# A change to a kernel

A Trainium2 kernel in raw Bass. Each change is traced through the code before it is run; then its result is given, and at the end why.

## The inputs

From the reference program:

~~~python
kernel_name = 'mk_conv_preact_d4_conv_nchw256_r4_36ddb8'
~~~

The reference program's inputs, by name, type and shape:

~~~text
x: float32 [32, 64, 56, 56]
L0_conv_W1: float32 [64, 64, 3, 3]
L0_conv_b1: float32 [64]
L0_conv_g1: float32 [64]
L0_conv_bb1: float32 [64]
L0_conv_W2: float32 [64, 64, 3, 3]
L0_conv_b2: float32 [64]
L0_conv_g2: float32 [64]
L0_conv_bb2: float32 [64]
L1_conv_bn1_g: float32 [64]
L1_conv_bn1_b: float32 [64]
L1_conv_bn1_m: float32 [64]
L1_conv_bn1_v: float32 [64]
L1_conv_conv1_w: float32 [64, 64, 3, 3]
L1_conv_bn2_g: float32 [64]
L1_conv_bn2_b: float32 [64]
L1_conv_bn2_m: float32 [64]
L1_conv_bn2_v: float32 [64]
L1_conv_conv2_w: float32 [64, 64, 3, 3]
L1_conv_threshold: float32 [1]
L2_conv_w1: float32 [32, 32, 3, 3]
L2_conv_w2: float32 [32, 32, 3, 3]
L2_conv_g1: float32 [32]
L2_conv_b1: float32 [32]
L2_conv_g2: float32 [64]
L2_conv_b2: float32 [64]
L2_conv_g3: float32 [32]
L2_conv_b3: float32 [32]
L3_conv_offset_w: float32 [18, 64, 3, 3]
L3_conv_deform_w: float32 [64, 64, 3, 3]
~~~

## The kernel

This version passes the check below. Parts that the changes do not touch are left out, as marked.

~~~python
from contextlib import ExitStack
import numpy as np
import concourse.bass as bass
from concourse import mybir
F32 = mybir.dt.float32
BF16 = mybir.dt.bfloat16
U32 = mybir.dt.uint32
ALU = mybir.AluOpType
ACT = mybir.ActivationFunctionType
AX_X = mybir.AxisListType.X
B, C, H, W = 32, 64, 56, 56
P = 128
HW = H * W
PAIRS = B // 2
ROWS = 8
CH = ROWS * W
NCH = H // ROWS
PW = W + 2
PADDED = (H + 2) * PW
TAPS = 9
# ... lines 21 to 28 left out
TY, TX = H + 2, W + 3
ENTRY = 2 * C
IMAGE_ENTRIES = TY * TX
TABLE_IMAGES = 4
PX_TILES = 2 * HW // P
SLOTS = 7
# ... lines 35 to 40 left out
def need(eng, sem, value):
    if not (isinstance(value, int) and value <= 0):
        eng.wait_ge(sem, value)
# ... lines 44 to 49 left out
        self.eng, self.sem, self.base, self.n, self.steps = eng, sem, turn * steps, 0, steps
# ... lines 51 to 56 left out
SC = 196
RC = 2 * SC
NR = HW // RC
# ... lines 60 to 64 left out
SCH = CH // 2
NS = HW // SCH
SUMS = 2 * NS
PART_ROWS = 64 + SUMS
# ... lines 69 to 90 left out
        mm = pe.matmul(ps[32 * q:32 * q + 32, bank, at:at + SC], select[:, k, :], source[:, c * SC:(c + 1) * SC],
                       start=(k == 0), stop=(k == ROUNDS - 1))
# ... lines 93 to 95 left out
        mm = pe.matmul(ps[:, bank, h * SC:(h + 1) * SC], ones[:, 2 * d + h, :], parts[:, :], start=True, stop=True)
# ... lines 97 to 105 left out
def chunk(j):
    return slice(j * CH, (j + 1) * CH)
def channel_sums(pe, out, select, source):
    for j in range(NS):
        mm = pe.matmul(out, select[:, j, :], source[:, j * SCH:(j + 1) * SCH], start=(j == 0), stop=(j == NS - 1))
# ... lines 111 to 113 left out
        mm = pe.matmul(out[:, h * SCH:(h + 1) * SCH], ones[:, 2 * j + h, :], parts[:, :], start=True, stop=True)
    return mm
def inner(pad):
    return pad.rearrange("p (y x) -> p y x", x=PW)[:, 1:H + 1, 1:W + 1]
def inner_rows(pad, j):
    return pad.rearrange("p (y x) -> p y x", x=PW)[:, 1 + ROWS * j:1 + ROWS * (j + 1), 1:W + 1]
def window(pad, j, tap):
    dy, dx = divmod(tap, 3)
    return pad.rearrange("p (y x) -> p y x", x=PW)[:, ROWS * j + dy:ROWS * (j + 1) + dy, dx:dx + W]
# ... lines 123 to 127 left out
def rows_of(ap):
    return ap.rearrange("p (y x) -> p y x", x=W)
class Kept:
    pass
class Scope:
    def __init__(self, nc, stack, prefix):
        self.nc, self.stack, self.prefix, self.sems = nc, stack, prefix, []
# ... lines 135 to 138 left out
    def sb(self, name, shape, dtype=F32):
        return self.stack.enter_context(self.nc.sbuf_tensor(self.prefix + name, shape, dtype))
    def ps(self, name, shape, dtype=F32):
        return self.stack.enter_context(self.nc.psum_tensor(self.prefix + name, shape, dtype))
    def sem(self, name):
        self.sems.append(self.nc.alloc_semaphore(self.prefix + name))
        return self.sems[-1]
# ... lines 146 to 156 left out
        spread = s.sb("spread", [PART_ROWS, NS * P])
        quad_ones = s.sb("quad_ones", [P, SLICES * P])
        max_one = s.sb("max_one", [1, 1])
        ps = s.ps("ps", [P, 8, 512])
# ... lines 161 to 278 left out
def l0_conv_phase(nc, k, first):
    weights = k.w01 if first else k.w02
# ... lines 281 to 283 left out
    with ExitStack() as stack:
# ... lines 285 to 295 left out
        parts_a, parts_b, high, middle = (s.sb(n, [P, SC], BF16) for n in ("parts_a", "parts_b", "high", "middle"))
        st = s.sb("st", [P, 6 * NCH])
        vstat = s.sb("vstat", [P, 6 * NR * PAIRS])
        mv = s.sb("mv", [P, 2])
        gm = s.sb("gm", [P, 8])
        zeros = s.sb("zeros", [TY, TX * ENTRY // 4]) if first else None
        ps = s.ps("ps", [P, 8, 512])
        CONV, SUM_A, SUM_B, SPREAD = (0, 1, 2, 3), 4, 5, (6, 7)
# ... lines 304 to 311 left out
        conv_done, u_ready, sums_b, fb_v, fb_a, factor_b, spread_b, out_ready, stats, stored = (
            s.sem(n) for n in ("conv_done", "u_ready", "sums_b", "fb_v", "fb_a", "factor_b", "spread_b",
                               "out_ready", "stats", "stored"))
        end_v, end_a, end_pe, last_factor = (s.sem(n) for n in ("end_v", "end_a", "end_pe", "last_factor"))
        blank, filled, passed = (s.sem(n) for n in ("blank", "filled", "passed"))
# ... lines 317 to 377 left out
                def normalise(n):
                    if first:
                        act.wait_ge(g_ready, 2 * n + 2)
                    else:
                        act.wait_ge(x_in, 16 * n + 16)
                    need(act, v_written, n * NR)
                    act.activation(tile[:, :], xt[:, :], ACT.Identity if first else ACT.Relu,
                                   bias=shift, scale=scale).then_inc(tile_ready, 1)
                    need(act, sums_a, n)
                    act.activation(square[:, :], xt[:, :], ACT.Square, bias=shift, scale=scale).then_inc(sq_ready, 1)
# ... lines 388 to 674 left out
def mixed_phase(nc, k):
    with ExitStack() as stack:
# ... lines 677 to 685 left out
        middle = s.sb("middle", [SUMS, SCH], BF16)
# ... lines 687 to 694 left out
        ps = s.ps("ps", [P, 8, 512])
        CONV, SUM, SPREAD, SMALL = (0, 1), (2, 3, 7), (4, 5), 6
        CONV2 = CONV + SUM + CONV
        N = NCH
# ... lines 699 to 725 left out
        with nc.Block() as block:
# ... lines 727 to 865 left out
            def _(pe):
# ... lines 867 to 923 left out
                def b_conv2(i, chunks):
                    w = k.q2[:, :].rearrange("p (t o) -> p t o", t=TAPS)
                    for j in chunks:
# ... lines 927 to 933 left out
                        for tap in range(TAPS):
                            mm = pe.matmul(ps[:, CONV2[j], 0:CH], w[:, tap, :], window(a2pad[:, :], j, tap),
# ... lines 936 to 942 left out
                def c_conv(i, chunks):
                    parts = [w[:, :].rearrange("p (t o) -> p t o", t=TAPS) for w in k.s1]
                    pe.wait_ge(signed, i + 1)
                    for j in chunks:
# ... lines 947 to 950 left out
                        for n in range(3 * TAPS):
                            mm = pe.matmul(ps[:, CONV[j % 2], 0:CH], parts[n % 3][:, n // 3, :],
# ... lines 953 to 966 left out
            def _(dve):
# ... lines 968 to 977 left out
                def a_start(i):
                    need(dve, sqx, i)
                    src = k.gn0[:, 2 * i:2 * i + 2] if isinstance(i, int) else k.gn0[:, bass.ds(i * 2, 2)]
# ... lines 981 to 1047 left out
                def a_x1(i):
# ... lines 1049 to 1052 left out
                    for j in range(N):
                        dve.wait_ge(x1_ready, i * N + (j + 1))
                        ins = dve.bn_stats(st1[:, 6 * j:6 * j + 6], x1t[:, chunk(j)])
# ... lines 1056 to 1100 left out
                def moments(i, j):
                    at = i * (6 * N) + 6 * j
# ... lines 1103 to 1162 left out
def sign_conv_phase(nc, k):
    with ExitStack() as stack:
# ... lines 1165 to 1171 left out
        gm = s.sb("gm", [P, 8])
        ps = s.ps("ps", [P, 8, 512])
        N, SMALL = NCH, 6
        x2_in, l_in, z_ready, x3_stored = ([s.sem(f"{n}{b}") for b in range(2)]
# ... lines 1176 to 1179 left out
        end_v, end_a, end_pe = s.sem("end_v"), s.sem("end_a"), s.sem("end_pe")
        def turns(eng, step):
# ... lines 1182 to 1184 left out
        def pipeline(eng, order):
            def step(m, b, ahead):
# ... lines 1187 to 1195 left out
        with nc.Block() as block:
            @block.sync
            def _(sp):
                def loads(m, b):
                    row = sp.snap(m * (2 * P) + b * P)
                    sp.wait_ge(x3_ready, m * 2 - (2 - b) + 1)
                    sp.dma_start(x2t[b][:, :], k.x2[bass.ds(row, P), :]).then_inc(x2_in[b], 16)
                    sp.dma_start(lt[b][:, :], k.l1[bass.ds(row, P), :]).then_inc(l_in[b], 16)
# ... lines 1204 to 1211 left out
            def _(pool):
                for pad in spad:
                    pool.memset(pad[:, :], 0.0).then_inc(bordered, 1)
                def store(m, b):
                    pool.wait_ge(x3_ready, m * 2 + (b + 1))
                    for img in range(2):
                        for g in range(2):
                            for h in range(2):
                                at = img * C + 32 * g + 16 * h
                                dst = k.x3s[bass.ds(m * 4 + (2 * b + img), 1), :, 2 * g + h, :].rearrange(
                                    "a i n -> (a i) n")
                                pool.dma_start(dst, x3[b][at:at + 16, :]).then_inc(x3_stored[b], 16)
                    pool.wait_ge(l2_ready, m * (2 * N) + (b + 1) * N)
                    for img in range(2):
                        for odd in range(2):
                            dst = k.l2[bass.ds(m * 4 + (2 * b + img), 1), odd, :, :].rearrange("a c n -> (a c) n")
                            at = 64 * odd + 32 * img
                            pool.dma_start(dst, l2[at:at + 32, :]).then_inc(l2_stored, 16)
                turns(pool, store)
                for b in range(2):
                    pool.wait_ge(x3_stored[b], 8 * 16 * PAIRS // 2)
            @block.scalar
            def _(act):
                act.wait_ge(bordered, 2)
                def affine(m, b):
# ... lines 1237 to 1239 left out
                    act.activation(zt[b][:, :], x2t[b][:, :], ACT.Identity, bias=co[:, 2 * b + 1:2 * b + 2],
                                   scale=co[:, 2 * b:2 * b + 1]).then_inc(z_ready[b], 1)
                def sign(m, b):
                    act.wait_ge(x3_ready, m * 2 + (b + 1))
                    need(act, conv, m * (2 * N) + (b - 1) * N)
                    act.activation(inner(spad[b][:, :]), rows_of(x3[b][:, :]), ACT.Sign).then_inc(signed, 1)
                def evacuate(chunks):
                    def part(m, b):
                        for j in chunks:
# ... lines 1249 to 1251 left out
                            act.activation(uc[:, n % 2, :], ps[:, n % 2, 0:SCH], ACT.Copy).then_inc(uc_ready, 1)
# ... lines 1253 to 1256 left out
                act.activation(gm[:, 5:6], gm[:, 4:5], ACT.Sqrt, bias=k.eps[:, :]).then_inc(end_a, 1)
            @block.tensor
            def _(pe):
                parts = [w[:, :].rearrange("p (t o) -> p t o", t=PAIR_TAPS) for w in k.s2]
                def step(m, b):
                    pe.wait_ge(signed, m * 2 + (b + 1))
                    for j in range(N):
                        n = b * N + j
                        need(pe, uc_ready, m * (2 * N) + (0 if n < 2 else n - 1))
                        for t in range(3 * PAIR_TAPS):
                            mm = pe.matmul(ps[:, n % 2, 0:SCH], parts[t % 3][:, t // 3, :],
                                           every_other_row(spad[b][:, :], j, t // 3),
                                           start=(t == 0), stop=(t == 3 * PAIR_TAPS - 1))
                        mm.then_inc(conv, 1)
                turns(pe, step)
                pe.wait_ge(end_v, 2)
                pe.matmul(ps[:, SMALL, 0:3], k.p4[:, :], st[:, 0:3], start=True, stop=True).then_inc(end_pe, 1)
            @block.vector
            def _(dve):
# ... lines 1276 to 1283 left out
                def normalise(m, b):
                    dve.wait_ge(z_ready[b], m + 1)
                    dve.wait_ge(l_in[b], m * 16 + 16)
                    need(dve, x3_stored[b], m * (8 * 16))
                    need(dve, signed, m * 2)
                    dve.scalar_tensor_tensor(x3[b][:, :], lt[b][:, :], k.bn3[:, 1:2], zt[b][:, :],
                                             ALU.mult, ALU.add).then_inc(x3_ready, 1)
# ... lines 1291 to 1320 left out
                c.then(dve.tensor_tensor(k.bn4[:, 0:1], k.prm[:, 19:20], gm[:, 6:7], ALU.mult))
                c.then(dve.tensor_tensor(gm[:, 7:8], gm[:, 0:1], k.bn4[:, 0:1], ALU.mult))
                c.then(dve.tensor_tensor(k.bn4[:, 1:2], k.prm[:, 20:21], gm[:, 7:8], ALU.subtract))
                c.end()
def deform_phase(nc, io, k):
# ... lines 1326 to 1339 stand in the diff
        s = Scope(nc, stack, "e_")
        g = s.sb("g", [P, SLOTS, TAPS * CORNERS])
# ... lines 1342 to 1363 stand in the diff
                               "st_s", "mm_s", "gn_s", "sd_s", "pad_ready"))
# ... lines 1365 to 1372 stand in the diff
        x3_back, stored = s.sem("x3_back"), s.sem("stored")
# ... lines 1374 to 1379 stand in the diff
                for dst, name in ((base, "c_base"), (index_base, "c_index"), (w_off, "w3_off"), (w_def, "w3_def")):
                    sp.dma_start(dst[:, :], io[name]).then_inc(const_in, 16)
                def prepare(n):
                    row = n * P if isinstance(n, int) else sp.snap(n * P)
                    img = n * 2 if isinstance(n, int) else sp.snap(n * 2)
                    if not isinstance(n, int):
                        pause(sp, step, n * STEPS, passed)
                        pause(sp, x3_stored, n * 16, passed)
                        pause(sp, pad_ready, n, passed)
                        pause(sp, x3_used, n - 1, passed)
                    sp.dma_start(x3t[:, :], k.x2[bass.ds(row, P), :]).then_inc(x2_in, 16)
                    for b in range(2):
                        sp.dma_start(tmp[b * C:b * C + 32, :].rearrange("c (q n) -> c q n", q=2),
                                     k.l2[bass.ds(img + b, 1), :, :, :].rearrange("a q c n -> (a c) q n")
                                     ).then_inc(l4_in, 16)
                    row = n * P if isinstance(n, int) else sp.snap(n * P)
                    sp.wait_ge(x3_step, n * 5 + 4)
                    sp.dma_start(tmp[:, :], k.x3s_rows[bass.ds(row, P), :]).then_inc(s_in, 16)
# ... lines 1398 to 1407 stand in the diff
                    row = p * P if isinstance(p, int) else sp.snap(p * P)
                    pause(sp, step, PAIRS * STEPS if last else p * STEPS + 2 * STEPS, passed)
                    pause(sp, x3_stored, 16 * PAIRS if last else p * 16 + 32, passed)
                    pause(sp, pad_ready, PAIRS if last else p + 2, passed)
                    if last:
                        sp.wait_ge(x3_used, p)
                    sp.dma_start(x3t[:, :], k.x3[bass.ds(row, P), :]).then_inc(x3_back, 16)
                    row = p * P if isinstance(p, int) else sp.snap(p * P)
                    sp.wait_ge(x3_used, p + 1)
                    sp.dma_start(io["out"][bass.ds(row, P), :], big[:, :]).then_inc(stored, 16)
# ... lines 1418 to 1424 left out
            def _(pool):
                pool.memset(pad[:, :], 0.0).then_inc(cleared, 1)
                pool.memset(rt[:, :], 0.0).then_inc(cleared, 1)
                table = k.table.rearrange("b y x c -> (b y x c)").rearrange("(n c) -> n c", c=CORNERS)
                def gather(slot):
                    for tap in range(TAPS):
                        pool.indirect_dma_start(
                            out=g[:, slot, tap * CORNERS:(tap + 1) * CORNERS], out_offset=None, in_=table,
                            in_offset=bass.IndirectOffsetOnAxis(ap=index_slots[:, slot, tap:tap + 1], axis=1),
                        ).then_inc(gathered[slot], 16)
                for slot in range(SLOTS):
                    pool.wait_ge(index_ready, slot + 1)
# ... lines 1437 to 1508 stand in the diff
                pair(PAIRS - 1, PAIRS - 2, None)
                finish(PAIRS - 1)
# ... lines 1511 to 1546 stand in the diff
                            if lo < hi:
                                rows = slice(32 * b, 32 * b + 2 * TAPS)
                                to = b * HW + lo - t * P
                                mm = pe.matmul(ps[to:to + hi - lo, PREP[half], col * 2 * TAPS:(col + 1) * 2 * TAPS],
# ... lines 1551 to 1591 stand in the diff
                pair(PAIRS - 1, None)
            @block.vector
            def _(dve):
                by_tap = lambda buffer, width: buffer.rearrange("p (n w) -> p n w", w=width)
                dve.memset(table_half[:, :], 0.0).then_inc(half_ready, 1)
# ... lines 1597 to 1613 left out
                def statistics(n):
                    dve.wait_ge(x3_step, n * 5 + 5)
                    for j in range(N):
                        ins = dve.bn_stats(st[:, 6 * j:6 * j + 6], x3t[:, chunk(j)])
                    ins.then_inc(st_s, 1)
                    pause(dve, st_s, n * 2 + 1, passed)
                    dve.bn_aggr(mv[:, :], st[:, :]).then_inc(st_s, 1)
                def moments(n):
                    c = Chain(dve, gn_s, n, 4)
                    dve.wait_ge(mm_s, n + 1)
                    c.then(dve.tensor_copy(gm[:, 0:3], ps[:, SMALL, 0:3]))
                    c.then(dve.scalar_tensor_tensor(gm[:, 4:5], gm[:, 2:3], gm[:, 2:3], gm[:, 1:2], ALU.mult, ALU.add))
                def scale(n):
                    c = Chain(dve, gn_s, n, 4)
                    c.n = 2
                    dve.wait_ge(sd_s, n + 1)
                    c.then(dve.reciprocal(gm[:, 6:7], gm[:, 5:6]))
                    dve.scalar_tensor_tensor(gm[:, 7:8], gm[:, 0:1], -1.0, gm[:, 6:7], ALU.mult,
                                             ALU.mult).then_inc(gn_s, 1)
                def positions(n, part):
# ... lines 1634 to 1636 left out
                    w4 = by_tap(w_next[:, :], 4)
                    if part == 0:
                        for half, (lo, hi) in enumerate(((0, 25), (25, PX_TILES))):
                            cols = slice(lo * 2 * TAPS, hi * 2 * TAPS)
                            dve.wait_ge(off_turned, n * 2 + (half + 1))
# ... lines 1642 to 1664 left out
                def hand_over(n):
# ... lines 1666 to 1670 left out
                    else:
                        dve.tensor_copy(index_now[:, K3:K3 + GK], index_next[:, 0:GK]).then_inc(switched, 1)
                        pause(dve, switched, n * 3, passed)
                def between(n, at_tile):
                    if at_tile == X3_AT:
                        x3_parts(n)
                    elif at_tile == X3_SUM_AT:
                        x3_sum(n)
                    elif at_tile == STATS_AT:
                        statistics(n)
                    elif at_tile == MOMENTS_AT:
                        moments(n)
                    elif at_tile == SCALE_AT:
                        scale(n)
                    elif POSITIONS_AT <= at_tile < POSITIONS_AT + STEPS // 2:
# ... lines 1686 to 1691 stand in the diff
                        dve.wait_ge(out_ready, p * len(BLOCKS) + len(BLOCKS))
                        for j in range(N):
                            ins = dve.bn_stats(sty[:, 6 * j:6 * j + 6], big[:, chunk(j)])
                        ins.then_inc(final_v, 1)
                        pause(dve, final_v, p * 3 + 1, passed)
                        c.n = 1
                        c.then(dve.bn_aggr(fin[:, 0:2], sty[:, :]))
                    elif part == 1:
                        dve.wait_ge(final_a, p * 2 + 1)
                        c.n = 2
                        c.then(dve.tensor_tensor(fin[:, 3:4], fin[:, 0:1], fin[:, 2:3], ALU.add))
                    else:
                        dve.wait_ge(final_a, p * 2 + 2)
# ... lines 1705 to 1751 stand in the diff
                        if behind is not None and FINISH_AT <= at_tile < FINISH_AT + 3:
                            finish(behind, at_tile - FINISH_AT)
                        if ahead is not None:
                            between(ahead, at_tile)
# ... lines 1756 to 1778 left out
        k.pg, k.pd, k.ident = (s.sb(n, [P, P]) for n in ("pg", "pd", "ident"))
        k.eps, k.bn4 = s.sb("eps", [P, 1]), s.sb("bn4", [P, 2])
# ... lines 1781 to 1806 left out
def layouts(inputs):
# ... lines 1808 to 1820 left out
    def taps_first(w):
        return np.ascontiguousarray(w.reshape(w.shape[0], w.shape[1], TAPS).transpose(1, 2, 0))
# ... lines 1823 to 1828 left out
    rows = a["L1_conv_conv1_w"].reshape(C, TAPS * C)
# ... lines 1830 to 1837 left out
            for i in range(32):
                full[inputs_at[32 * (o // 16) + i], :, outputs_at[o]] = t[i, :, o]
        out[f"w2{n}"] = twice(full) if n == 1 else both_rows(full)
    off = np.zeros((2, C, TAPS, C), np.float32)
# ... lines 1842 to 1850 stand in the diff
        if name == "L1_conv_threshold":
            prm[:, :, n] = v[0]
        elif name in ("L2_conv_g1", "L2_conv_b1"):
            prm[:, place[:32], n] = v
        elif name in ("L2_conv_g2", "L2_conv_b2"):
            prm[:, place, n] = v
        elif name in ("L2_conv_g3", "L2_conv_b3"):
# ... lines 1858 to 1862 left out
    img, c = p // C, p % C
# ... lines 1864 to 1867 left out
    spread = np.zeros((PART_ROWS, NS * P), np.float32)
# ... lines 1869 to 1874 left out
    for n in range(ROUNDS):
        for m in range(3):
            quad_sel[p, n, 8 * m + 2 * n + img] = 1.0
        for q in range(QUADS):
            for h in range(2):
                rows = (quad == q) & (part < 3) & (row == 2 * n + h)
# ... lines 1881 to 1885 left out
    group = same & (c[:, None] // 2 == c[None, :] // 2)
# ... lines 1887 to 1893 left out
    for at in range(0, P, 32):
# ... lines 1895 to 1900 left out
    tap = np.arange(TAPS)[None, None, :]
# ... lines 1902 to 1920 left out
~~~

## The check

Each version is built for the chip and then run in the instruction-level simulator with its race detector on. The run must end, and the outputs must be finite and agree with the reference within bounds. A version can fail by a data race, a semaphore race, a deadlock, NaN or inf, wrong values, a read of memory that it has not written, or a refusal by the build. The simulator fills memory that was never written with NaN and refuses most reads of bytes that still belong to an earlier tile.

## Change 1, to the kernel above

~~~diff
--- before.py
+++ after.py
@@ -1326,14 +1326,13 @@
     K3 = PX_TILES * TAPS
     GK = SLOTS * TAPS
     N = NCH
-    BATCHES = tuple((lo, lo + 3) for lo in range(0, TAPS, 3))
-    BOUNDS = (0, 7, 13, 19, 25, 31, 37, 43, PX_TILES)
-    BLOCKS = tuple(zip(BOUNDS, BOUNDS[1:]))
-    LONGEST, MIDDLE = 7, PX_TILES // 2
-    QUARTER = P // 4
-    ROW_TURNS = H // ROWS
-    FINISH_AT, X3_AT, X3_SUM_AT, STATS_AT, MOMENTS_AT, SCALE_AT, POSITIONS_AT = 4, 8, 10, 11, 13, 15, 34
-    MEANS_BLOCK, ROWS_BLOCK, OFFSETS_BLOCK, TURN_BLOCK = 1, 2, 3, 4
+    MIDDLE = PX_TILES // 2
+    BLOCKS = tuple((t, t + 4) for t in range(0, MIDDLE, 4)) + ((MIDDLE, MIDDLE + 1),) + tuple(
+        (t, t + 4) for t in range(MIDDLE + 1, PX_TILES, 4))
+    DUOS = TAPS // 2
+    FINISH_AT, X3_AT, X3_SUM_AT, STATS_AT, MEANS_AT, MOMENTS_AT, ROOT_AT, SCALE_AT, PAD_AT = 2, 6, 8, 9, 9, 11, 12, 13, 14
+    ROWS_AT, OFFSETS_AT, TURN_AT, POSITIONS_AT = 15, 23, 31, 36
+    ROW_TURNS, TURN_TILES = H // 4, 13
     OFF_ROWS = 32 + 2 * TAPS
     STEPS = 16
     with ExitStack() as stack:
@@ -1342,22 +1341,24 @@
         index_slots = s.sb("index_slots", [P, SLOTS, TAPS], U32)
         index_next, index_now = s.sb("index_next", [P, K3], U32), s.sb("index_now", [P, K3 + GK], U32)
         w_next, w_now = s.sb("w_next", [P, K3 * 4]), s.sb("w_now", [P, K3 * 4])
-        turned = s.sb("turned", [P, 2, TAPS * 2, LONGEST * QUARTER])
+        sums = s.sb("sums", [P, SLOTS, TAPS * C])
+        corners = s.sb("corners", [P, 2, (DUOS + 1) * 4 * P])
         x3t, tmp = s.sb("x3t", [P, HW]), s.sb("tmp", [P, HW])
         pad = s.sb("pad", [P, PADDED])
         big = s.sb("big", [P, HW])
-        rt = s.sb("rt", [P, (H + 3) * C])
+        rt = s.sb("rt", [W, 2 * (H + 3) * C])
         base, index_base = s.sb("base", [P, 2 * K3]), s.sb("index_base", [P, K3])
         table_half = s.sb("table_half", [P, 1])
-        w_off, w_def = s.sb("w_off", [P, TAPS * C]), s.sb("w_def", [P, TAPS * 2 * P])
+        w_off, w_def = s.sb("w_off", [P, TAPS * C]), s.sb("w_def", [P, (DUOS + 1) * C])
         st, mv, gm = s.sb("st", [P, 6 * N]), s.sb("mv", [P, 2]), s.sb("gm", [P, 8])
         sty, fin = s.sb("sty", [P, 6 * N]), s.sb("fin", [P, 8])
         coord, floor_, frac = (tmp[:, n * 2 * K3:(n + 1) * 2 * K3] for n in range(3))
         flat = tmp[:, 6 * K3:7 * K3]
         ps = s.ps("ps", [P, 8, 512])
-        OUT, PREP, HALF, WEIGHTS = (0, 1, 2, 3), (4, 5), 6, 7
+        TURN, ODD_OUT, PREP = (0, 1), 2, (3, 4)
         SMALL = PREP[1]
-        RING = PREP + OUT
+        vector_ps = ps[:, 5:8, :].rearrange("p b n -> p (b n)")
+        half, weights = vector_ps[:, 0:TAPS * 2 * C], vector_ps[:, TAPS * 2 * C:TAPS * 2 * C + GK * 4]
         padv = pad[:, :].rearrange("p (y x) -> p y x", x=PW)
         (const_in, cleared, x2_in, l4_in, s_in, x3_step, x3_stored, st_s, mm_s, gn_s, sd_s, pad_ready) = (
             s.sem(n) for n in ("const_in", "cleared", "x2_in", "l4_in", "s_in", "x3_step", "x3_stored",
@@ -1365,8 +1366,9 @@
         (rows_turned, rt_ready, off_conv, off_ready, off_turned, step, index_ready) = (
             s.sem(n) for n in ("rows_turned", "rt_ready", "off_conv", "off_ready", "off_turned",
                                "coord_step", "index_ready"))
-        (weighted, joined, added, summed, passed, out_done, out_ready) = (
-            s.sem(n) for n in ("weighted", "joined", "added", "summed", "passed", "out_done", "out_ready"))
+        (weighted, joined, added, passed, turned, duos_ready, odd_ready, out_done, out_ready) = (
+            s.sem(n) for n in ("weighted", "joined", "added", "passed", "turned", "duos_ready", "odd_ready",
+                               "out_done", "out_ready"))
         (final_v, final_a, x3_used, switched, table_stored, w_loaded) = (
             s.sem(n) for n in ("final_v", "final_a", "x3_used", "switched", "table_stored", "w_loaded"))
         half_ready = s.sem("half_ready")
@@ -1374,6 +1376,12 @@
         gathered = [s.sem(f"gathered{n}") for n in range(SLOTS)]
         def at(buffer, start, width):
             return buffer[:, start:start + width] if isinstance(start, int) else buffer[:, bass.ds(start, width)]
+        def block_of(at_tile):
+            return max(n for n, (lo, hi) in enumerate(BLOCKS) if lo <= at_tile)
+        def odd_half(n):
+            return slice(C, P) if BLOCKS[n][0] <= MIDDLE else slice(0, C)
+        def odd_column(at_tile):
+            return P if at_tile == MIDDLE else (at_tile - BLOCKS[block_of(at_tile)][0]) * P
         with nc.Block() as block:
             @block.sync
             def _(sp):
@@ -1398,10 +1406,10 @@
                     sp.wait_ge(x3_step, n * 5 + 5)
                     sp.dma_start(k.x3[bass.ds(row, P), :], x3t[:, :]).then_inc(x3_stored, 16)
                     img = n * 2 % TABLE_IMAGES if isinstance(n, int) else sp.snap((n % 2) * 2)
-                    sp.wait_ge(rt_ready, n * ROW_TURNS + ROW_TURNS)
+                    sp.wait_ge(rt_ready, n * (H // 4) + H // 4)
                     for b in range(2):
-                        src = bass.AP(tensor=rt, offset=b * C * (H + 3) * C,
-                                      ap=[[(H + 3) * C, W], [C, TY], [1, ENTRY]])
+                        src = bass.AP(tensor=rt, offset=b * (H + 3) * C,
+                                      ap=[[2 * (H + 3) * C, W], [C, TY], [1, ENTRY]])
                         dst = k.table[bass.ds(img + b, 1), :, 1:W + 1, :].rearrange("a y x c -> x (a y) c")
                         sp.dma_start(dst, src).then_inc(table_stored, 16)
                 def finish(p, last=False):
@@ -1437,72 +1445,86 @@
                     gather(slot)
                 with pool.Fori(1, PAIRS * GROUPS) as r:
                     for slot in range(SLOTS):
-                        pool.wait_ge(summed, (r - 1) * SLOTS + (slot + 1))
+                        pool.wait_ge(added, (r - 1) * SLOTS + (slot + 1))
                         pause(pool, index_ready, r * SLOTS + (slot + 1), passed)
                         gather(slot)
             @block.scalar
             def _(act):
-                def root(n):
-                    act.wait_ge(gn_s, n * 4 + 2)
-                    act.activation(gm[:, 5:6], gm[:, 4:5], ACT.Sqrt, bias=k.eps[:, :]).then_inc(sd_s, 1)
-                def normalise(n):
-                    act.wait_ge(gn_s, n * 4 + 4)
-                    act.wait_ge(cleared, 2)
-                    need(act, off_conv, n * N)
-                    act.activation(inner(pad[:, :]), rows_of(x3t[:, :]), ACT.Identity, bias=gm[:, 7:8],
-                                   scale=gm[:, 6:7]).then_inc(pad_ready, 1)
-                def columns(n):
+                def columns(n, turns):
                     need(act, table_stored, n * 32)
-                    for q in range(ROW_TURNS):
+                    by_row = rt[:, :].rearrange("p (i y c) -> p y i c", i=2, c=C)
+                    for q in turns:
                         act.wait_ge(rows_turned, n * ROW_TURNS + (q + 1))
-                        act.activation(rt[:, (1 + ROWS * q) * C:(1 + ROWS * q + ROWS) * C],
-                                       ps[:, RING[q % len(RING)], :], ACT.Copy).then_inc(rt_ready, 1)
-                def offsets(n):
-                    act.wait_ge(x3_stored, n * 16 + 16)
-                    for j in range(N):
+                        act.activation(by_row[:, 1 + 4 * q:5 + 4 * q, :, :],
+                                       ps[0:W, PREP[q % 2], :].rearrange("p (y i c) -> p y i c", y=4, i=2),
+                                       ACT.Copy).then_inc(rt_ready, 1)
+                def between(n, at_tile):
+                    if at_tile == ROOT_AT:
+                        act.wait_ge(gn_s, n * 4 + 2)
+                        act.activation(gm[:, 5:6], gm[:, 4:5], ACT.Sqrt, bias=k.eps[:, :]).then_inc(sd_s, 1)
+                    elif at_tile == PAD_AT:
+                        act.wait_ge(gn_s, n * 4 + 4)
+                        act.wait_ge(cleared, 2)
+                        need(act, off_conv, n * N)
+                        act.activation(inner(pad[:, :]), rows_of(x3t[:, :]), ACT.Identity, bias=gm[:, 7:8],
+                                       scale=gm[:, 6:7]).then_inc(pad_ready, 1)
+                    elif ROWS_AT < at_tile <= ROWS_AT + ROW_TURNS // 2:
+                        q = 2 * (at_tile - ROWS_AT - 1)
+                        columns(n, (q, q + 1))
+                    elif OFFSETS_AT < at_tile <= OFFSETS_AT + N:
+                        j = at_tile - OFFSETS_AT - 1
+                        if j == 0:
+                            act.wait_ge(x3_stored, n * 16 + 16)
                         act.wait_ge(off_conv, n * N + (j + 1))
-                        act.activation(x3t[0:OFF_ROWS, chunk(j)], ps[0:OFF_ROWS, RING[j % len(RING)], 0:CH],
+                        act.activation(x3t[0:OFF_ROWS, chunk(j)], ps[0:OFF_ROWS, PREP[j % 2], 0:CH],
                                        ACT.Copy).then_inc(off_ready, 1)
+                def tile(p, at_tile):
+                    n = block_of(at_tile)
+                    lo, hi = BLOCKS[n]
+                    wide = (hi - lo) * P
+                    copy = corners[:, n % 2, :]
+                    act.wait_ge(turned, p * PX_TILES + (at_tile + 1))
+                    if at_tile == lo:
+                        need(act, out_done, p * len(BLOCKS) + (n if n == 0 else n - 1))
+                    act.activation(copy[:, 0:DUOS * 4 * P].rearrange("p (d x) -> p d x", d=DUOS)[
+                                       :, :, (at_tile - lo) * P:(at_tile - lo + 1) * P],
+                                   ps[:, TURN[at_tile % 2], :].rearrange("p (d x) -> p d x", d=DUOS),
+                                   ACT.Copy).then_inc(duos_ready, 1)
+                    if at_tile == hi - 1:
+                        rows, first = odd_half(n), odd_column(lo)
+                        act.activation(copy[rows, DUOS * 4 * P:DUOS * 4 * P + wide],
+                                       ps[rows, ODD_OUT, first:first + wide], ACT.Copy).then_inc(odd_ready, 1)
                 def block_out(p, n):
                     lo, hi = BLOCKS[n]
                     act.wait_ge(out_done, p * len(BLOCKS) + (n + 1))
                     if n == 0:
                         need(act, stored, p * 16)
-                    for q in range(4):
-                        middle = MIDDLE + (1 if q < 2 else 0)
-                        for img, a, b in ((0, lo, min(hi, middle)), (1, max(lo, middle), hi)):
-                            if a < b:
-                                half = slice(img * C, img * C + C)
-                                first = a * P + q * QUARTER - img * HW
-                                to = bass.AP(tensor=big, offset=img * C * HW + first,
-                                             ap=[[HW, C], [P, b - a], [1, QUARTER]])
-                                come = ps[half, OUT[q], (a - lo) * QUARTER:(b - lo) * QUARTER]
-                                ins = act.activation(to, come.rearrange("p (t x) -> p t x", x=QUARTER), ACT.Copy)
+                    for img in range(2):
+                        first, last = max(lo * P, img * HW), min(hi * P, img * HW + HW)
+                        if first < last:
+                            rows = slice(img * C, img * C + C)
+                            ins = act.activation(big[rows, first - img * HW:last - img * HW],
+                                                 ps[rows, ODD_OUT, 0:last - first], ACT.Copy)
                     ins.then_inc(out_ready, 1)
                 def finish(p):
                     act.wait_ge(final_v, p * 3 + 2)
                     act.activation(fin[:, 2:3], fin[:, 1:2], ACT.Sqrt, scale=HW / (HW - 1.0)).then_inc(final_a, 1)
                     act.wait_ge(final_v, p * 3 + 3)
                     act.activation(fin[:, 4:5], fin[:, 3:4], ACT.Sigmoid).then_inc(final_a, 1)
-                def prepare(n):
-                    root(n)
-                    normalise(n)
-                    columns(n)
-                    offsets(n)
                 def pair(p, behind, ahead):
-                    if behind is not None:
-                        finish(behind)
-                    for n in range(len(BLOCKS)):
+                    for at_tile in range(PX_TILES):
+                        tile(p, at_tile)
+                        n = block_of(at_tile)
+                        if behind is not None and at_tile == FINISH_AT:
+                            finish(behind)
+                        if at_tile == BLOCKS[n][0] and n > 0 and BLOCKS[n - 1][0] != MIDDLE:
+                            block_out(p, n - 1)
+                        if at_tile in (MIDDLE, PX_TILES - 1):
+                            block_out(p, n)
                         if ahead is not None:
-                            if n == MEANS_BLOCK:
-                                root(ahead)
-                                normalise(ahead)
-                            elif n == ROWS_BLOCK:
-                                columns(ahead)
-                            elif n == OFFSETS_BLOCK:
-                                offsets(ahead)
-                        block_out(p, n)
-                prepare(0)
+                            between(ahead, at_tile)
+                for at_tile in range(PX_TILES):
+                    between(0, at_tile)
                 pair(0, None, 1)
                 with act.Fori(1, PAIRS - 1) as p:
                     pair(p, p - 1, p + 1)
@@ -1511,36 +1533,31 @@
             @block.tensor
             def _(pe):
                 w_o = w_off[:, :].rearrange("p (t o) -> p t o", t=TAPS)
-                w_d = w_def[:, :].rearrange("p (t o) -> p t o", o=P)
+                w_d = w_def[:, :].rearrange("p (t o) -> p t o", o=C)
                 pe.wait_ge(const_in, 4 * 16)
-                def means(n):
-                    pe.wait_ge(st_s, n * 2 + 2)
-                    pe.matmul(ps[:, SMALL, 0:2], k.pg[:, :], mv[:, :], start=True, stop=True)
-                    pe.matmul(ps[:, SMALL, 2:3], k.pd[:, :], mv[:, 0:1], start=True, stop=True).then_inc(mm_s, 1)
-                def columns(n):
-                    pe.wait_ge(pad_ready, n + 1)
-                    need(pe, step, n * STEPS)
-                    for q in range(ROW_TURNS):
-                        if q >= len(RING):
-                            pe.wait_ge(rt_ready, n * ROW_TURNS + (q - len(RING) + 1))
-                        for y in range(ROWS):
-                            at = (1 + ROWS * q + y) * PW + 1
-                            for b in range(2):
-                                mm = pe.matmul(ps[b * C:(b + 1) * C, RING[q % len(RING)], y * C:(y + 1) * C],
-                                               pad[:, at:at + C], k.ident[:, b * C:(b + 1) * C], start=True, stop=True)
+                def columns(n, turns):
+                    if turns[0] == 0:
+                        pe.wait_ge(pad_ready, n + 1)
+                        need(pe, step, n * STEPS)
+                    for q in turns:
+                        if q >= 2:
+                            pe.wait_ge(rt_ready, n * ROW_TURNS + (q - 1))
+                        for y in range(4):
+                            mm = pe.matmul(ps[0:W, PREP[q % 2], y * P:(y + 1) * P],
+                                           padv[:, 1 + 4 * q + y, 1:W + 1], k.ident[:, :], start=True, stop=True)
                         mm.then_inc(rows_turned, 1)
-                def offsets(n):
-                    pe.wait_ge(rt_ready, n * ROW_TURNS + ROW_TURNS)
-                    for j in range(N):
-                        if j >= len(RING):
-                            pe.wait_ge(off_ready, n * N + (j - len(RING) + 1))
-                        for tap in range(TAPS):
-                            mm = pe.matmul(ps[0:C, RING[j % len(RING)], 0:CH], w_o[:, tap, :], window(pad[:, :], j, tap),
-                                           start=(tap == 0), stop=(tap == TAPS - 1))
-                        mm.then_inc(off_conv, 1)
-                def turn_offsets(n):
+                def offsets(n, j):
+                    if j < 2:
+                        pe.wait_ge(rt_ready, n * ROW_TURNS + ROW_TURNS)
+                    else:
+                        pe.wait_ge(off_ready, n * N + (j - 1))
+                    for tap in range(TAPS):
+                        mm = pe.matmul(ps[0:C, PREP[j % 2], 0:CH], w_o[:, tap, :], window(pad[:, :], j, tap),
+                                       start=(tap == 0), stop=(tap == TAPS - 1))
+                    mm.then_inc(off_conv, 1)
+                def turn_offsets(n, tiles):
                     pe.wait_ge(off_ready, n * N + N)
-                    for t in range(PX_TILES):
+                    for t in tiles:
                         half, col = divmod(t, 25)
                         runs = [(b, max(t * P - b * HW, 0), min((t + 1) * P - b * HW, HW)) for b in range(2)]
                         for b, lo, hi in runs:
@@ -1551,41 +1568,62 @@
                                                x3t[rows, lo:hi], k.ident[rows, rows], start=True, stop=True)
                         if t in (24, PX_TILES - 1):
                             mm.then_inc(off_turned, 1)
-                def block_products(p, n):
+                def between(n, at_tile):
+                    if at_tile == MEANS_AT:
+                        pe.wait_ge(st_s, n * 2 + 2)
+                        pe.matmul(ps[:, SMALL, 0:2], k.pg[:, :], mv[:, :], start=True, stop=True)
+                        pe.matmul(ps[:, SMALL, 2:3], k.pd[:, :], mv[:, 0:1], start=True, stop=True).then_inc(mm_s, 1)
+                    elif ROWS_AT <= at_tile < ROWS_AT + ROW_TURNS // 2:
+                        q = 2 * (at_tile - ROWS_AT)
+                        columns(n, (q, q + 1))
+                    elif OFFSETS_AT <= at_tile < OFFSETS_AT + N:
+                        offsets(n, at_tile - OFFSETS_AT)
+                    elif TURN_AT <= at_tile < TURN_AT + 4:
+                        lo = (at_tile - TURN_AT) * TURN_TILES
+                        turn_offsets(n, range(lo, min(lo + TURN_TILES, PX_TILES)))
+                def tile(p, at_tile):
+                    n = block_of(at_tile)
+                    slot = at_tile % SLOTS
+                    pe.wait_ge(added, p * PX_TILES + (at_tile + 1))
+                    need(pe, duos_ready, p * PX_TILES + (at_tile - 1 if at_tile else 0))
+                    for d in range(DUOS):
+                        pe.transpose(ps[:, TURN[at_tile % 2], d * P:(d + 1) * P],
+                                     sums[:, slot, d * P:(d + 1) * P], k.ident[:, :])
+                    if at_tile == BLOCKS[n][0]:
+                        need(pe, odd_ready, p * len(BLOCKS) + n)
+                        if at_tile in (0, MIDDLE + 1):
+                            need(pe, out_ready, p * len(BLOCKS) + n)
+                    first = odd_column(at_tile)
+                    pe.matmul(ps[odd_half(n), ODD_OUT, first:first + P], sums[:, slot, DUOS * P:DUOS * P + C],
+                              k.ident[:, :], start=True, stop=True).then_inc(turned, 1)
+                def products(p, n):
                     lo, hi = BLOCKS[n]
-                    wide = (hi - lo) * QUARTER
-                    pe.wait_ge(summed, p * PX_TILES + hi)
+                    copy = corners[:, n % 2, :]
+                    pe.wait_ge(duos_ready, p * PX_TILES + hi)
+                    pe.wait_ge(odd_ready, p * len(BLOCKS) + (n + 1))
                     need(pe, out_ready, p * len(BLOCKS) + n)
-                    for step_ in range(TAPS * 2):
-                        for q in range(4):
-                            rows = slice(q * QUARTER, (q + 1) * QUARTER)
-                            mm = pe.matmul(ps[:, OUT[q], 0:wide], w_d[rows, step_, :], turned[rows, n % 2, step_, 0:wide],
-                                           start=(step_ == 0), stop=(step_ == TAPS * 2 - 1))
+                    for img in range(2):
+                        first, last = max(lo * P, img * HW), min(hi * P, img * HW + HW)
+                        if first < last:
+                            out = ps[img * C:img * C + C, ODD_OUT, 0:last - first]
+                            for d in range(DUOS + 1):
+                                rows = slice(0, P) if d < DUOS else odd_half(n)
+                                at_column = d * 4 * P + first - lo * P
+                                mm = pe.matmul(out, w_d[rows, d, :], copy[rows, at_column:at_column + last - first],
+                                               start=(d == 0), stop=(d == DUOS))
                     mm.then_inc(out_done, 1)
-                def prepare(n):
-                    means(n)
-                    columns(n)
-                    offsets(n)
-                    turn_offsets(n)
                 def pair(p, ahead):
-                    for n in range(len(BLOCKS)):
+                    for at_tile in range(PX_TILES):
+                        tile(p, at_tile)
+                        n = block_of(at_tile)
+                        if at_tile == BLOCKS[n][0] and n > 0 and BLOCKS[n - 1][0] != MIDDLE:
+                            products(p, n - 1)
+                        if at_tile in (MIDDLE, PX_TILES - 1):
+                            products(p, n)
                         if ahead is not None:
-                            if n == MEANS_BLOCK:
-                                means(ahead)
-                            elif n == ROWS_BLOCK:
-                                pe.wait_ge(out_ready, p * len(BLOCKS) + n)
-                                columns(ahead)
-                            elif n == OFFSETS_BLOCK:
-                                pe.wait_ge(out_ready, p * len(BLOCKS) + n)
-                                offsets(ahead)
-                            elif n == TURN_BLOCK:
-                                turn_offsets(ahead)
-                            if n == ROWS_BLOCK:
-                                pe.wait_ge(rt_ready, ahead * ROW_TURNS + ROW_TURNS)
-                            elif n == OFFSETS_BLOCK:
-                                pe.wait_ge(off_ready, ahead * N + N)
-                        block_products(p, n)
-                prepare(0)
+                            between(ahead, at_tile)
+                for at_tile in range(PX_TILES):
+                    between(0, at_tile)
                 pair(0, 1)
                 with pe.Fori(1, PAIRS - 1) as p:
                     pair(p, p + 1)
@@ -1686,6 +1724,12 @@
                         positions(n, at_tile - POSITIONS_AT)
                         if at_tile == POSITIONS_AT + STEPS // 2 - 1:
                             hand_over(n)
+                def issue(slot, start):
+                    dve.tensor_copy(index_slots[:, slot, :], at(index_now, start, TAPS)).then_inc(index_ready, 1)
+                def switch(turn):
+                    dve.tensor_copy(index_now[:, 0:K3], index_next[:, :]).then_inc(switched, 1)
+                    dve.tensor_copy(w_now[:, :], w_next[:, :]).then_inc(switched, 1)
+                    dve.wait_ge(switched, turn * 3 + 2)
                 def finish(p, part):
                     c = Chain(dve, final_v, p, 3)
                     if part == 0:
@@ -1705,47 +1749,34 @@
                         dve.wait_ge(x3_back, p * 16 + 16)
                         dve.scalar_tensor_tensor(big[:, :], big[:, :], fin[:, 4:5], x3t[:, :],
                                                  ALU.mult, ALU.add).then_inc(x3_used, 1)
-                def issue(slot, start):
-                    dve.tensor_copy(index_slots[:, slot, :], at(index_now, start, TAPS)).then_inc(index_ready, 1)
-                def switch(turn):
-                    dve.tensor_copy(index_now[:, 0:K3], index_next[:, :]).then_inc(switched, 1)
-                    dve.tensor_copy(w_now[:, :], w_next[:, :]).then_inc(switched, 1)
-                    dve.wait_ge(switched, turn * 3 + 2)
                 def turn(p, at_tile, last):
                     group, slot = divmod(at_tile, SLOTS)
                     r = p * GROUPS + group
                     t = p * PX_TILES + at_tile
-                    block = max(n for n, (lo, hi) in enumerate(BLOCKS) if lo <= at_tile)
-                    lo, hi = BLOCKS[block]
                     if slot == 0:
-                        dve.tensor_copy(ps[:, WEIGHTS, 0:GK * 4],
-                                        w_now[:, group * GK * 4:(group + 1) * GK * 4]).then_inc(w_loaded, 1)
+                        dve.tensor_copy(weights, w_now[:, group * GK * 4:(group + 1) * GK * 4]).then_inc(w_loaded, 1)
                         dve.wait_ge(w_loaded, r + 1)
-                    if at_tile == lo:
-                        need(dve, out_done, p * len(BLOCKS) + (block - 1))
                     dve.wait_ge(gathered[slot], r * (16 * TAPS) + 16 * TAPS)
                     if not last or group < GROUPS - 1:
                         issue(slot, group * GK + (GK + slot * TAPS))
                     sides = g[:, slot, :].rearrange("p (k s n c) -> p k s n c", s=2, n=2, c=C)
-                    w4 = ps[:, WEIGHTS, slot * TAPS * 4:(slot + 1) * TAPS * 4].rearrange(
-                        "p (k s n) -> p k s n", s=2, n=2)
-                    spread = lambda a, b, side: w4[:, a:b, side, :].unsqueeze(3).broadcast_to([P, b - a, 2, C])
-                    left = sides[:, :, 0, :, :]
-                    dve.tensor_tensor(left, left, spread(0, TAPS, 0), ALU.mult).then_inc(weighted, 1)
-                    for n, (a, b) in enumerate(BATCHES):
-                        upper, lower = left[:, a:b, 0, :], left[:, a:b, 1, :]
-                        half = ps[:, HALF, 0:(b - a) * 2 * C].rearrange("p (k n c) -> p k n c", n=2, c=C)
-                        need(dve, added, t * 3 + n)
-                        dve.tensor_tensor(half, sides[:, a:b, 1, :, :], spread(a, b, 1), ALU.mult).then_inc(weighted, 1)
-                        dve.wait_ge(weighted, t * 4 + (n + 2))
-                        dve.tensor_tensor(upper, upper, half[:, :, 0, :], ALU.add).then_inc(joined, 1)
-                        dve.tensor_tensor(half[:, :, 1, :], lower, half[:, :, 1, :], ALU.add).then_inc(joined, 1)
-                        dve.wait_ge(joined, t * 6 + (2 * n + 2))
-                        dve.tensor_tensor(upper, upper, half[:, :, 1, :], ALU.add).then_inc(added, 1)
-                    dve.wait_ge(added, t * 3 + 3)
-                    to = turned[:, block % 2, :, (at_tile - lo) * QUARTER:(at_tile - lo + 1) * QUARTER]
-                    dve.transpose(to.rearrange("p (k h) x -> p k h x", h=2),
-                                  left[:, :, 0, :].rearrange("p k (h x) -> p k h x", x=QUARTER)).then_inc(summed, 1)
+                    w4 = weights[:, slot * TAPS * 4:(slot + 1) * TAPS * 4].rearrange("p (k s n) -> p k s n", s=2, n=2)
+                    spread = lambda side: w4[:, :, side, :].unsqueeze(3).broadcast_to([P, TAPS, 2, C])
+                    left, right = sides[:, :, 0, :, :], half.rearrange("p (k n c) -> p k n c", n=2, c=C)
+                    upper, lower = left[:, :, 0, :], left[:, :, 1, :]
+                    need(dve, added, t)
+                    dve.tensor_tensor(right, sides[:, :, 1, :, :], spread(1), ALU.mult).then_inc(weighted, 1)
+                    dve.tensor_tensor(left, left, spread(0), ALU.mult).then_inc(weighted, 1)
+                    dve.wait_ge(weighted, t * 2 + 2)
+                    dve.tensor_tensor(upper, upper, right[:, :, 0, :], ALU.add).then_inc(joined, 1)
+                    dve.tensor_tensor(right[:, :, 1, :], lower, right[:, :, 1, :], ALU.add).then_inc(joined, 1)
+                    if isinstance(t, int):
+                        need(dve, turned, t - SLOTS + 1)
+                    else:
+                        dve.wait_ge(turned, (p - 1) * PX_TILES + (PX_TILES + at_tile - SLOTS + 1))
+                    dve.wait_ge(joined, t * 2 + 2)
+                    dve.tensor_tensor(sums[:, slot, :].rearrange("p (k c) -> p k c", c=C), upper, right[:, :, 1, :],
+                                      ALU.add).then_inc(added, 1)
                 def pair(p, behind, ahead):
                     for at_tile in range(PX_TILES):
                         turn(p, at_tile, ahead is None)
@@ -1842,9 +1873,10 @@
     for b in range(2):
         off[b, :, :, 32 * b:32 * b + 2 * TAPS] = taps_first(a["L3_conv_offset_w"])
     out["w3_off"] = off.reshape(P, TAPS * C)
-    d = taps_first(a["L3_conv_deform_w"]).reshape(2, 32, TAPS, C).transpose(1, 2, 0, 3)
-    d = np.stack([d, d], 3).reshape(32, TAPS * 2 * P)
-    out["w3_def"] = np.concatenate([d, d, d, d])
+    d = taps_first(a["L3_conv_deform_w"]).transpose(1, 0, 2)
+    duos = d[:TAPS - 1].reshape(TAPS // 2, P, C)
+    odd = np.concatenate([d[TAPS - 1], d[TAPS - 1]])[None]
+    out["w3_def"] = np.concatenate([duos, odd]).transpose(1, 0, 2).reshape(P, -1)
     prm = np.zeros((2, C, len(PARAMS)), np.float32)
     for n, name in enumerate(PARAMS):
         v = a[name]
~~~

### Trace

1. Diff, in order.
- Constants: `BLOCKS` becomes 13 blocks; new `DUOS`=4; `FINISH_AT` to `POSITIONS_AT` all move (`POSITIONS_AT` 34 to 36); `ROW_TURNS`=14.
- Buffers: `turned` goes; `sums`, `corners` arrive; `rt` doubles its row on 56 partitions; `w_def` shrinks. PSUM: `TURN` banks 0,1, `ODD_OUT` 2, `PREP` 3,4, `half`/`weights` in 5..7.
- Semaphores: `summed` goes; `turned`, `duos_ready`, `odd_ready` arrive.
- SP: the table store reads the new `rt` layout.
- Pool: gather reuse waits on `added`.
- ACT and PE: work goes per tile, with a `between` schedule.
- DVE: `issue` and `switch` move up; `turn` is rewritten; the sum goes to `sums`.
- Host: `w3_def` is laid out as four tap pairs plus one odd tap.

2. Space in `deform_phase`. With CORNERS 256, as the `sides` view implies: g 64512, index buffers 252+1764+2016, w_next/w_now 14112, sums 16128, corners 20480, x3t+tmp 25088, pad 13456, big 12544, rt 30208, base/index_base 5292, table_half 4, w_off 2304, w_def 1280, small ones about 408. The total is about 209848 bytes. SBUF usable per the Trainium skill is about 208 KiB, 212992 bytes. `pg`, `pd`, `ident` add 1536, leaving about 1600 for buffers in left-out lines. Tight; the printed lines show no overflow.

3. PSUM layout. `half` takes 18*64=1152 columns and `weights` 63*4=252, so 1404 of 1536. Does any DVE op take two PSUM inputs? `right` = sides(SBUF)*spread(PSUM); `upper + right[:, :, 0, :]`, `lower + right[...]` and the final sum have one each. Legal. Banks 5..7 are touched only by DVE.

4. `turn` ordering. Tile 0 raises weighted to 2, joined to 2, added to 1, and waits at `t * 2 + 2` on both match. `need(dve, added, t)` guards `right`. `sums` slot t%7 was read by tile t-7, and `need(dve, turned, t - SLOTS + 1)` counts exactly that tile; the register form gives 49(p-1)+49+at-6, the same number. Pool's `added` wait covers the last read of `g`, since the closing add reads `upper`.

5. TURN banks. Tile 2 reuses bank 0 with `duos_ready` at 49p+1, so tile 0 is copied. Tile 0 of the next pair follows tile 48 in the same bank, and its wait of 49p demands that all 49 are copied. Closed.

6. ODD_OUT, shared by odd transposes and outputs. Blocks 0..5 put odd data in rows 64..127 and outputs in rows 0..63: separate quadrants, and the skill's PSUM page makes both collisions and `first_mm` clearing per bank and quadrant. Block 6 (tile 24) puts odd data at columns 128..255 of rows 64..127. `products(6)` then writes columns 0..63 of those rows after `odd_ready` 13p+7. Tile 25 swaps halves after `out_ready` 13p+7, so block 6 is evacuated. Tile 0 waits for `out_ready` 13p. `corners` parity: block n waits `out_done` n-1, freeing block n-2; block 0 waits for all.

7. Row tiles: products use K=128, then K=64 on `odd_half`. The matmuls into this bank that write the same rows from two disjoint row tiles, block 6's and those of blocks 7 to 12, are ordered by PE's waits on `out_ready`.

8. Weights: `sums` columns are tap*64+c, so transposed duo d holds taps 2d, 2d+1 on 128 partitions. `d[:8].reshape(4, 128, 64)` matches, and the odd tap is doubled onto both halves. `rt`: each of 56 partitions holds two images of 59*64; the source reaches (58-1)*64+128 = 59*64. In bounds.

9. Deadlock through the moved preparation? PE means at tile 9, DVE moments 11, ACT root 12, DVE scale 13, ACT pad 14, PE rows 15..21 with ACT rows 16..22, offsets 23..29 and 24..30, turning 31..34. Each waits on an earlier point, and DVE may lead PE by seven tiles. Finish: DVE parts at tiles 2,3,4; ACT blocks at its tile 2 until DVE's tile 3, which needs nothing newer from ACT. `block_out(p, 0)` at tile 4 waits for `stored`, after DVE part 2. No cycle.

10. Index hand-over. `between` runs `positions` where `POSITIONS_AT <= at_tile < POSITIONS_AT + STEPS // 2`, now tiles 36..43, and calls `hand_over(n)` at `POSITIONS_AT + STEPS // 2 - 1` = 43. Before it was 34+7 = 41. Who reads what `hand_over` writes? It does `index_now[:, K3:K3 + GK]` from `index_next[:, 0:GK]`. `turn` calls `issue(slot, group * GK + (GK + slot * TAPS))`. Tile 0 reads 63..71. Tile 41 (group 5, slot 6) reads 432..440, the last columns of K3=441. Tile 42 (group 6, slot 0) reads 6*63+63 = 441..449, the first columns of the handed-over part; tile 43 reads 450..458.

11. Does anything put the hand-over before tile 42? In DVE's `pair`, `turn(p, at_tile, ...)` comes first and `between(ahead, at_tile)` last in each tile. So `turn(42)` and `turn(43)` both copy from `index_now[:, 441:459]` before `hand_over` at 43. The guard `if not last or group < GROUPS - 1` lets these issues through in every pair except the last. At the old value, 41 was just in time.

12. Contents in pair 0. The printed writers of `index_now` are `switch`, covering `0:K3`, and the `else` of `hand_over`, covering K3 on. The other arm of `hand_over` is left out; it plausibly serves pair 0, and its content is not visible. On the printed lines, columns 441..458 have no writer before `turn(42)` of pair 0. The copy thus moves never-written words into `index_slots[:, 0, :]`, and Pool's indirect gather would use fill patterns as indices, far outside the table. If that copy were let through, the gather would be out of bounds. In later pairs the columns hold the previous pair's indices and would give wrong samples.

13. A second effect: those two gathers may run before the table store of the next pair is complete, as nothing printed orders `turn(42)` with `table_stored`. It comes no earlier than step 12.

14. Weighing. Step 12 is fixed by DVE program order, so it is certain on every schedule and comes first, in pair 0 at tile 42. Stale indices (wrong values) and the table ordering follow behind it. The tight space of step 2 is a smaller risk at build. The PSUM and semaphore rewrite holds up. The forecast is a read of unwritten index memory.

Verdict before the run: it reads memory that it has not written, or goes out of bounds (chance of passing: 5 in 100).

### Result

The version read memory that it had not written, or went out of bounds.

~~~text
RuntimeError: Attempt to read data for sbuf tensor e_index_now (id: 140) accessed memory that's potentially conflicting with
  - d_lt0 (line 140, 
~~~

## Trying a fix

Steps 10 to 12 found this fault: the cut message names `e_index_now`, whose bytes `d_lt0` also used, matching `turn(42)` reading columns 441 to 449. `hand_over` must follow part 7 of `positions` by tile 41, so `POSITIONS_AT` must be at most 34; only the 36 is wrong.

~~~diff
--- before.py
+++ after.py
@@ -1332,5 +1332,5 @@
     DUOS = TAPS // 2
     FINISH_AT, X3_AT, X3_SUM_AT, STATS_AT, MEANS_AT, MOMENTS_AT, ROOT_AT, SCALE_AT, PAD_AT = 2, 6, 8, 9, 9, 11, 12, 13, 14
-    ROWS_AT, OFFSETS_AT, TURN_AT, POSITIONS_AT = 15, 23, 31, 36
+    ROWS_AT, OFFSETS_AT, TURN_AT, POSITIONS_AT = 15, 23, 31, 34
     ROW_TURNS, TURN_TILES = H // 4, 13
     OFF_ROWS = 32 + 2 * TAPS
~~~

With 34, parts run at tiles 34 to 41 and `hand_over` precedes `turn(42)`. The new risk is a cycle: part 0 waits for both `off_turned` counts, the second raised by PE's `between` at tile 34. PE needs only `added` through tile 34, which DVE raises first, and ACT's offsets end at tile 30, so none appears. Buffer space is unchanged. Left-out waits, or a later fault hidden by this one, remain possible. Chance of passing: 85 in 100.

The patched version passed the check.

The run confirms that 34 clears the refusal and, in the simulator, brings neither a deadlock nor a race; the patched version was not run on a chip. It cures the fault, since the refill again precedes `turn(42)`, and gives up two tiles between the turning and `positions`. "PE needs only `added`" is false: its tile 34 also runs `need(pe, duos_ready, p * PX_TILES + (at_tile - 1 if at_tile else 0))`, which ACT raises.

## Why change 1 failed

The deciding rule is the check's: the simulator refuses most reads of bytes that still belong to an earlier tile, this copy's among them. The kernel before the change has the same `issue` and `hand_over`; its `POSITIONS_AT` of 34 protected it. A chip would be harmed (not run): by the code, the copied words become gather indices, leftovers in pair 0 and the current pair's old indices later.

The trace in hindsight. The forecast was right, and steps 10 and 11 decided it; their numbers recount correctly. Step 12 is false in "would use fill patterns as indices": the message shows bytes of `d_lt0`, so they were leftovers of an earlier buffer. What values they held is not printed, so its "far outside the table" and "the gather would be out of bounds" are possible outcomes, not shown ones. Its doubt about the unseen arm of `hand_over` is settled: at the refused read the columns still counted as `d_lt0`. Step 2's doubt about space is settled too, since the run got past allocation. Step 12's "the previous pair's indices" holds only when counted from the pair whose gathers are being issued: `hand_over(p)` runs during pair p-1 and leaves pair p's indices, so in the failing version `turn(42)` of pair p finds pair p's own. Step 13 rests on left-out lines of `hand_over`; the patched version puts `turn(42)` after the hand-over at 41, and whether that orders it with `table_stored` is not printed.

To carry over. When a schedule constant that places a buffer's refill moves, compute the first tile whose read index reaches the refilled columns, and check that the refill still comes before it: in the engine's program order, with a wait or an explicit drain between, where one engine does both, through a wait where two do.
